# A change to a kernel

A Trainium2 kernel in raw Bass. Each change is traced through the code before it is run; then its result is given, and at the end why.

## The inputs

From the reference program:

~~~python
kernel_name = 'mk_recurrent_d2_jaxref_r8_03f8a8'
~~~

The reference program's inputs, by name, type and shape:

~~~text
L0_attn_x: float32 [8, 512, 128]
L0_attn_Wz: float32 [128, 128]
L0_attn_bz: float32 [128]
L0_attn_Wx: float32 [128, 128]
L0_attn_bx: float32 [128]
L0_attn_WB: float32 [128, 16]
L0_attn_bB: float32 [16]
L0_attn_WC: float32 [128, 16]
L0_attn_bC: float32 [16]
L0_attn_Wdt: float32 [128, 128]
L0_attn_bdt: float32 [128]
L0_attn_A_log: float32 [128, 16]
L0_attn_Wout: float32 [128, 128]
L0_attn_bout: float32 [128]
L0_ffn_router_w: float32 [8, 128]
L0_ffn_w1_w: float32 [8, 512, 128]
L0_ffn_w1_b: float32 [8, 512]
L0_ffn_w2_w: float32 [8, 128, 512]
L0_ffn_w2_b: float32 [8, 128]
L0_ffn_wg_w: float32 [8, 512, 128]
L0_ffn_wg_b: float32 [8, 512]
L1_attn_WQ: float32 [128, 128]
L1_attn_WK: float32 [128, 128]
L1_attn_WV: float32 [128, 128]
L1_ffn_w_ln1: float32 [128]
L1_ffn_Wq: float32 [128, 1024]
L1_ffn_Wkva: float32 [128, 48]
L1_ffn_Wkvb: float32 [16, 512]
L1_ffn_Wo: float32 [1024, 128]
L1_ffn_w_ln2: float32 [128]
L1_ffn_Wgate: float32 [128, 8]
L1_ffn_expert_bias: float32 [8]
L1_ffn_Wg: float32 [8, 128, 64]
L1_ffn_Wu: float32 [8, 128, 64]
L1_ffn_Wd: float32 [8, 64, 128]
L1_ffn_sWg: float32 [1, 128, 64]
L1_ffn_sWu: float32 [1, 128, 64]
L1_ffn_sWd: float32 [1, 64, 128]
~~~

## The kernel

This version passes the check below. Parts that the changes do not touch are left out, as marked.

~~~python
from contextlib import ExitStack
import numpy as np
import concourse.bass as bass
from concourse import mybir
ACT = mybir.ActivationFunctionType
ALU = mybir.AluOpType
AX = mybir.AxisListType
BF16 = mybir.dt.bfloat16
F32 = mybir.dt.float32
F32R = mybir.dt.float32r
I32 = mybir.dt.int32
U32 = mybir.dt.uint32
B, L, D, N = 8, 512, 128, 16
TB = L // 128
NT = B * TB
E0, F0 = 8, 512
TILE = 256
NTILE = 2 * B * L // TILE + E0 - 1
CLUMP = 3
FC = F0 // 128
H, DH, R, ROPE, NOPE = 16, 64, 16, 32, 32
E1, I1 = 8, 64
EPS = 1e-5
THETA = 100000.0
BIG = 1e30
TABLES = {ACT.Exp: ("exp",), ACT.Tanh: ("exp", "gelu"), ACT.Gelu: ("gelu",), ACT.Ln: ("ln",)}
SWITCH = 40.0
LAG = {"pe": 200.0, "dve": 150.0, "act": 150.0, "pool": 100.0, "sp": 2500.0}
class Step:
    func = None
    def __init__(self, lane, emit, after, ns, key, sem, inc, lag):
        self.lane, self.emit, self.ns, self.key = lane, emit, ns, key
        self.after = [a for a in after if a is not None]
        self.sem, self.inc, self.lag, self.value = sem, inc, lag, None
class Queues:
    def __init__(self, sems):
        self.sems, self.steps, self.key = sems, [], 0.0
    def add(self, lane, emit, after=(), ns=100.0, sem=None, lag=None):
        lag = lag or LAG[lane]
        s = Step(lane, emit, after, ns, (self.key, len(self.steps)), sem or self.sems[lane], 16 if sem else 1, lag)
        self.steps.append(s)
        return s
# ... lines 43 to 46 left out
        at = {lane: 0.0 for lane in lanes}
# ... lines 48 to 82 left out
    def emit(self, lane, eng):
        seen = {}
        for s in self.queue[lane]:
            need = {}
            for a in s.after:
                k = a.sem.name
                if a.value > seen.get(k, 0) and a.value > need.get(k, (0, None))[0]:
                    need[k] = (a.value, a.sem)
            for k, (value, sem) in need.items():
                eng.wait_ge(sem, value)
                seen[k] = value
            s.emit(eng).then_inc(s.sem, s.inc)
class Place:
    def __init__(self, nc):
        self.nc, self.at = nc, -(-nc.sbuf_base // 64) * 64
    def tensor(self, name, shape, dt=F32):
        size = 2 if dt == BF16 else 4
        for n in shape[1:]:
            size *= n
        t = self.nc.alloc_sbuf_tensor_at("t_" + name, list(shape), dt, offset=self.at)
        self.at += -(-size // 32) * 32
        assert self.at <= self.nc.sbuf_usable_end, (name, self.at)
        return t
class Ring:
    def __init__(self, bufs, after=()):
        self.bufs, self.i, self.last = list(bufs), 0, [tuple(after)] * len(bufs)
    def take(self):
        k = self.i % len(self.bufs)
        self.i += 1
        free = self.last[k]
        assert free is not None, "taken before it was handed back"
        self.last[k] = None
        return self.bufs[k], list(free), k
    def give(self, k, *steps):
        assert self.last[k] is None
        self.last[k] = steps
def host_constants():
# ... lines 120 to 135 left out
    keys[0:32], keys[64:96] = np.tile(cos, (2, 1)), np.tile(sin, (2, 1))
    cos, sin = np.repeat(cos, 8, 0), np.repeat(sin, 8, 0)
    first = np.tile(8.0 - np.arange(8, dtype=np.float32), (128, 1))
    keep = np.ones((128, 8, NT), np.float32)
    keep[:, :, 0] = 0
    start = np.tile(TILE * np.arange(NTILE, dtype=np.float32), (128, 1))
    half = np.zeros((128, 4, 128), np.float32)
# ... lines 143 to 151 left out
def col(width):
    out, at = {}, 0
    for name, n in width:
        out[name] = (at, at + n)
        at += n
    return out, at
CP, CP_N = col([("ident", 128), ("first", 8)])
CA, CA_N = col([("gather", 128), ("keep", 8 * NT), ("start", NTILE), ("spread", 1024)])
CQ, CQ_N = col([("cos", L), ("sin", L), ("keys", L), ("half", 512)])
CB, CB_N = col([("tri", 128), ("causal", 128), ("ident", 128)])
WA, WA_N = col([("z", 128), ("x", 128), ("dt", 128), ("B", 128), ("C", 128), ("router", 8)])
WQ, WQ_N = col([("rope", 512), ("key", 128)])
WM, WM_N = col([("g", 640), ("u", 640), ("gate", 8), ("v", 128)])
BV, BV_N = col([("z", 1), ("x", 1), ("B", 1), ("C", 1), ("dt", 1), ("A", 16), ("ln1", 1), ("ln2", 1)])
WF, WF_N = col([("out", 128), ("bout", 128)])
WG, WG_N = col([("qT", 128), ("kT", 128), ("down", 640), ("ebias", 8)])
GN = F0 + FC
UN = 2 * F0 + FC + D
def host_layout(x):
# ... lines 171 to 175 left out
    out["wa"] = cat(g("L0_attn_Wz"), g("L0_attn_Wx"), g("L0_attn_Wdt"), np.tile(wB, (1, 8)), np.tile(wC, (1, 8)),
                    g("L0_ffn_router_w").T)
    rep = lambda v: np.tile(v, 8).reshape(128, 1)
# ... lines 179 to 181 left out
    down = zero(5, 128, 128)
    down[:4] = g("L1_ffn_Wd").reshape(4, 128, 128)
    down[4, :64] = g("L1_ffn_sWd")[0]
    row = lambda v: np.tile(v.reshape(1, -1), (128, 1))
# ... lines 186 to 208 left out
def recurrent_moe_block(nc, a, dbg=None):
    ctx = ExitStack()
    place = Place(nc)
    sb = place.tensor
    sem = lambda name: ctx.enter_context(nc.semaphore(name))
    q = Queues({lane: sem("s_" + lane) for lane in ("sp", "pe", "act", "dve", "pool")})
    def cols(ap):
        n = 1
        for s in ap.shape[1:]:
            n *= s
        return n
    def act(out, in_, func, after=(), bias=None, scale=1.0):
        ns = 0.833 * cols(in_) + 90 + 90 * ((bias is not None) + (not isinstance(scale, float)))
        kw = {} if bias is None else {"bias": bias}
        s = q.add("act", lambda e: e.activation(out, in_, func, scale=scale, **kw), after, ns)
        s.func = func
        return s
    def tt(lane, out, x, y, op, after=()):
        ns = (cols(out) + 66) / 0.96 if lane == "dve" else 2.1 * cols(out) + 150
        return q.add(lane, lambda e: e.tensor_tensor(out, x, y, op), after, ns)
    def ts(lane, out, x, s1, s2, op0, op1=None, after=(), half=True):
        c = cols(out)
        ns = (c * (0.5 if half else 1) + 66 + 60 * (not isinstance(s1, float)) + 60 * isinstance(s2, bass.AP)) / 0.96 if lane == "dve" else 0.9 * c + 150
        kw = {} if op1 is None else {"op1": op1}
        return q.add(lane, lambda e: e.tensor_scalar(out, x, s1, s2, op0=op0, **kw), after, ns)
    def stt(out, x, s, y, op0, op1, after=()):
        return q.add("dve", lambda e: e.scalar_tensor_tensor(out, x, s, y, op0, op1), after, (cols(out) + 80) / 0.96)
    def copy(out, x, after=(), half=False):
        return q.add("dve", lambda e: e.tensor_copy(out, x), after, (cols(out) * (0.5 if half else 1) + 66) / 0.96)
    def reduce(out, x, op, after=()):
        return q.add("dve", lambda e: e.tensor_reduce(out, x, AX.X, op), after, (cols(x) + 66) / 0.96)
    def dma(out, in_, slot, after=(), ns=None, lag=2500.0):
        raw = lambda x: x.bitcast(F32) if x.dtype == F32R else x
        return q.add("sp", lambda e: e.dma_start(raw(out), raw(in_)), after, ns or 60.0, sem=slot, lag=lag)
    def memset(lane, ap, v, after=()):
        return q.add(lane, lambda e: e.memset(ap, v), after, 60 + cols(ap) * 0.8)
    def mm(parts, after=()):
# ... lines 246 to 254 left out
        def emit(e):
            for o, w, x, start, stop in parts:
                i = e.matmul(o, w, x, start=start, stop=stop, skip_group_check=True)
            return i
        return q.add("pe", emit, after, ns)
    def transposes(parts, after=()):
        def emit(e):
            for o, x, i in parts:
                r = e.transpose(o, x, i)
            return r
        return q.add("pe", emit, after, 110.0 * len(parts))
    def f(t):
        return t.bitcast(F32)
    def split(hi, lo, src, after, lo_lane="pool", hi_lane="act", lo_after=()):
        h = act(hi, src, ACT.Copy, after) if hi_lane == "act" else copy(hi, src, after)
        l = tt(lo_lane, lo, src, f(hi), ALU.subtract, [h, *lo_after])
        return h, l
    def three(out, w, x):
        (wh, wl), (xh, xl) = w, x
        return [(out, wh, xh), (out, wh, xl), (out, wl, xh)]
    def group(parts):
        n = len(parts)
        return [(o, w, x, i == 0, i == n - 1) for i, (o, w, x) in enumerate(parts)]
    X = sb("X", [128, NT, D])
    XN = sb("XN", [128, NT, D])
    S0 = XN
    cp = sb("cp", [128, CP_N])
    cb = sb("cb", [128, CB_N], BF16)
    bv = sb("bv", [128, BV_N])
    small = sb("small", [128, 24])
    mv = sb("mv", [128, NT, 2])
    ve = sb("ve", [128, NT])
    rstd = sb("rstd", [128, NT])
    region_w = place.at
    xnT_b = [(sb(f"xnTh{i}", [128, L], F32R), sb(f"xnTl{i}", [128, L], F32R)) for i in range(3)]
    stk_b = [[sb(f"stk{i}{j}", [128, L], F32R) for j in range(4)] for i in range(2)]
    hv_b = [[sb(f"hv{i}{j}", [128, L], F32R) for j in range(4)] for i in range(1)]
    region_p = place.at
    bc_b = [(sb(f"Brep{i}", [128, L]), sb(f"Crep{i}", [128, L])) for i in range(2)]
    thz_b = [sb(f"thz{i}", [128, L]) for i in range(2)]
    tmp_b = [sb(f"tmp{i}", [128, L]) for i in range(4)]
    region_a = place.at
    abar_b = [sb(f"abar{i}", [128, L]) for i in range(3)]
    xdb_b = [sb(f"xdb{i}", [128, L]) for i in range(4)]
    hc_b = [sb(f"hc{i}", [128, L]) for i in range(8)]
    ca = sb("ca", [128, CA_N - 1024])
    spread = sb("spread", [128, 1024], F32R)
    wf = sb("wf", [128, WF_N])
    wa_h, wa_l = sb("wa_h", [128, WA_N], F32R), sb("wa_l", [128, WA_N], F32R)
    wout = sb("wout", [128, 128])
    rw = sb("rw", [128, 8])
    ones_b = sb("ones_b", [128, 128], BF16)
    one8 = sb("one8", [128, 8])
    zt = sb("zt", [128, TILE])
    logit = sb("logit", [128, NT, 8])
    pick_t = sb("pick_t", [128, NT, 8])
    pick_t2 = sb("pick_t2", [128, NT, 8])
    pick_r = sb("pick_r", [128, NT])
    oh = [sb(f"oh{i}", [128, NT, 8]) for i in range(2)]
    mx = [sb(f"mx{i}", [128, NT]) for i in range(2)]
    gate = [sb(f"gate{i}", [128, NT]) for i in range(2)]
    slot_f = [sb(f"slot_f{i}", [128, NT]) for i in range(2)]
    slot_u = [sb(f"slot_u{i}", [128, NT], U32) for i in range(2)]
    hot = sb("hot", [128, NT * 8], BF16)
    tot = sb("tot", [128, 8 * NT])
    cum = sb("cum", [128, 8 * NT])
    pre = sb("pre", [128, NT, 8])
    small8 = sb("small8", [128, 24 + NTILE])
    small8i = sb("small8i", [128, 32], I32)
# ... lines 324 to 327 left out
    wu_b = [(i, sb(f"weu{i}", [128, UN])) for i in range(2)]
    xt_b = [(i, sb(f"xt{i}", [128, 2, 128])) for i in range(3)]
    xT_b = [sb(f"xT{i}", [128, TILE]) for i in range(2 * CLUMP + 1)]
    ge_b = [sb(f"ge{i}", [128, FC, TILE]) for i in range(2 * CLUMP)]
    hd_b = [sb(f"hd{i}", [128, FC, TILE]) for i in range(2)]
    yt_b = [(i, sb(f"yt{i}", [128, 2, 128])) for i in range(3)]
    place.at = region_a
    gt_b = [(i, [sb(f"gt{i}{j}", [128, D]) for j in range(8)]) for i in range(2)]
    mo_b = [sb(f"mo{i}", [128, TB, D]) for i in range(2)]
    th_b = [sb(f"th{i}", [128, TB, D]) for i in range(2)]
    region_r = place.at
    s_in = [sem(f"s_in{i}") for i in range(12)]
    xin = a["x"].rearrange("b (t p) d -> p b t d", p=128)
    xo = a["out"].rearrange("b (t p) d -> p b t d", p=128)
    ident = cp[:, CP["ident"][0]:CP["ident"][1]]
    CAc = lambda name, lo=0, hi=None: ca[:, CA[name][0] + lo:(CA[name][1] if hi is None else CA[name][0] + hi)]
    raw_wa, raw_sp, raw_cb = wu_b[0][1][:, :WA_N], wu_b[1][1][:, :1024], wg_b[0][1][:, :CB_N]
# ... lines 345 to 369 left out
    W = lambda name: (wa_h[:, WA[name][0]:WA[name][1]], wa_l[:, WA[name][0]:WA[name][1]])
    ps = [ctx.enter_context(nc.psum_tensor(f"ps{i}", [128, 512], F32)) for i in range(8)]
# ... lines 372 to 377 left out
    Xs = nc.dram_tensor("sorted_x", (NTILE * TILE, D), F32, kind="Internal").ap()
    Ys = nc.dram_tensor("sorted_y", (NTILE * TILE, D), F32, kind="Internal").ap()
    c_zt = memset("pool", zt[:, :], 0.0)
    s_zero = sem("s_zero")
    c_zero = dma(Xs.rearrange("(k p r) d -> p k (r d)", p=128, r=TILE // 128),
                 zt[:, :].unsqueeze(1).to_broadcast([128, NTILE, TILE]), s_zero, [c_zt], lag=15000)
    stat = Ring(stat_b)
    xnT = Ring(xnT_b)
    def layer_norm(b, dst, after, extra_after=()):
        st, free, k = stat.take()
        T = slice(TB * b, TB * (b + 1))
        last = []
        for t in range(TB):
            s1 = q.add("dve", lambda e, t=t: e.bn_stats(st[:, t, :], X[:, TB * b + t, :]), [*after, *free], 200)
            s2 = q.add("dve", lambda e, t=t: e.bn_aggr(mv[:, TB * b + t, :], st[:, t, :]), [s1, *extra_after], 100)
            last.append(s2)
        stat.give(k, *last)
        v = ts("dve", ve[:, T], mv[:, T, 1], EPS, None, ALU.add, after=[*last, *extra_after])
        r = q.add("pool", lambda e: e.tensor_tensor(rstd[:, T], ve[:, T], mhalf, ALU.pow), [v, c_mh, *extra_after], 1000)
        out = []
        for t in range(TB):
            k = TB * b + t
            out.append(ts("dve", dst[:, k, :], X[:, k, :], mv[:, k, 0:1], rstd[:, k:k + 1], ALU.subtract, ALU.mult, after=[r, *extra_after]))
        return out
    def transpose_split(src, b, after):
        p, pf, pk = misc.take()
        t = transposes([(p[:, 128 * i:128 * (i + 1)], src[:, TB * b + i, :], ident) for i in range(TB)], [*after, *pf, in_cp])
        (h, l), xf, xk = xnT.take()
        hi = act(h[:, :], p[:, :], ACT.Copy, [t, *xf])
        lo = tt("dve", l[:, :], p[:, :], f(h[:, :]), ALU.subtract, [hi, *xf])
        misc.give(pk, lo)
        return (h, l), [hi, lo], xk
    def project(w, x, after):
        p, pf, pk = misc.take()
        m = mm(group(three(p[:, :], w, (x[0][:, :], x[1][:, :]))), [*after, *pf])
        return p, m, pk
    s_w = [[sem(f"s_w{i}{j}") for j in range(8)] for i in range(2)]
    stacks = Ring(list(enumerate(stk_b)))
    halves = Ring(hv_b)
    bc_ring = Ring(bc_b)
    thz_ring = Ring(thz_b)
    tmp = Ring(tmp_b)
# ... lines 420 to 426 left out
        p, m, pk = project(W("dt"), x, after)
# ... lines 428 to 439 left out
        p, m, pk = project(W("x"), x, after)
# ... lines 441 to 455 left out
        p, m, pk = project(W("B"), x, after)
# ... lines 457 to 459 left out
        p, m, pk = project(W("C"), x, after)
# ... lines 461 to 464 left out
        p, m, pk = project(W("z"), x, after)
# ... lines 466 to 469 left out
    def ssm_groups(b, w):
        stk, stk_k, moves, Br, Cr, bk = (w[k] for k in ("stk", "stk_k", "moves", "Br", "Cr", "bk"))
        eB, eC, thz, zk, ez = (w[k] for k in ("eB", "eC", "thz", "zk", "ez"))
        y, yf, yk = r_y.take()
        last_u, last_x, last_h = [], [], []
        ymm = None
        for r in range(4):
            parts, need, keys = [], [], []
            for j in range(4):
                g = 4 * j + r
                sel = spread[:, 128 * (g % 8):128 * (g % 8 + 1)]
                pd, df, dk = r_dt.take()
                md = mm([(pd[:, :], sel, stk[g // 8][:, :], True, True)], [*moves[g // 8], sp_done, *df])
                ab_, af, ak = a_ring.take()
                ea = act(ab_[:, :], pd[:, :], ACT.Exp, [md, c_A, *af], scale=negA[:, g:g + 1])
                r_dt.give(dk, ea)
                pu, uf, uk = r_u.take()
                mu = mm([(pu[:, :], sel, stk[2 + g // 8][:, :], True, True)], [*moves[2 + g // 8], sp_done, *uf])
                last_u += [md, mu]
                xd, xf, xk = x_ring.take()
                ux = tt("dve", xd[:, :], pu[:, :], Br[:, :], ALU.mult, [mu, eB, *xf])
                r_u.give(uk, ux)
                last_x.append(ux)
                sc = q.add("dve", lambda e, a0=ab_, b0=xd: e.tensor_tensor_scan(b0[:, :], a0[:, :], b0[:, :], 0.0, ALU.mult, ALU.add),
                           [ea, ux], 602)
                a_ring.give(ak, sc)
                hc, cf_, ck = hc_ring.take()
                mc = tt("dve" if b < 2 else "pool", hc[:, :], xd[:, :], Cr[:, :], ALU.mult, [sc, eC, *cf_])
                x_ring.give(xk, mc)
                last_h.append(mc)
                parts.append((y[32 * j:32 * (j + 1), :], CAc("gather", 32 * r, 32 * (r + 1)), hc[:, :], r == 0, r == 3))
                need.append(mc)
                keys.append(ck)
            ymm = mm(parts, [*need, *yf, in_ca])
            for ck in keys:
                hc_ring.give(ck, ymm)
        stacks.give(stk_k, *last_u)
        bc_ring.give(bk, *last_x, *last_h)
        yz, gf, gk = tmp.take()
        g1 = stt(yz[:, :], thz[:, :], 1.0, y[:, :], ALU.add, ALU.mult, [ez, ymm, *gf])
        r_y.give(yk, g1)
        thz_ring.give(zk, g1)
        p, pf, pk = misc.take()
        mo = mm([(p[:, 128 * t:128 * (t + 1)], yz[:, 128 * t:128 * (t + 1)], wout[:, :], True, True) for t in range(TB)], [g1, c_wout, *pf])
        tmp.give(gk, mo)
        s = tt("dve", S0[:, TB * b:TB * (b + 1), :], p[:, :].rearrange("p (t d) -> p t d", t=TB),
               wf[:, WF["bout"][0]:WF["bout"][1]].unsqueeze(1).to_broadcast([128, TB, 128]), ALU.add, [mo, in_wf, *xn_free[b]])
        misc.give(pk, s)
        return s
    xn_done = []
    s0_done = []
# ... lines 521 to 526 left out
        p, pf, pk = r_ga.take()
# ... lines 528 to 531 left out
        p, pf, pk = r_ga.take()
# ... lines 533 to 537 left out
    def front(b):
        q.key = 33.0 * (b - 1) - 10
        x, xs, xk = transpose_split(XN, b, xn_done[b])
        xl, fronts[b] = ssm_front(b, x, [*xs, *wa_done])
        xnT.give(xk, *xl)
# ... lines 543 to 571 left out
        p, pf, pk = r_eo.take()
# ... lines 573 to 606 left out
    xt_ring, xT_ring, ge_ring, hd_ring, yt_ring = Ring(xt_b), Ring(xT_b), Ring(ge_b), Ring(hd_b), Ring(yt_b)
    def expert_weights(dst, src, slot, i, after):
        def load(e):
            r = e.value_load(texp_i[0:1, i:i + 1], min_val=0, max_val=E0 - 1)
            return e.dma_start(dst[:, :], src[bass.ds(r, 1), :, :].rearrange("e p n -> p (e n)"))
        return q.add("sp", load, after, 300.0, sem=slot, lag=4000.0)
# ... lines 613 to 615 left out
        (xk_, xt), xf, xr = xt_ring.take()
        lx = dma(xt[:, :, :], Xs[TILE * i:TILE * (i + 1), :].rearrange("(j p) d -> p j d", p=128), s_xt[xk_], [*scattered, *xf])
        p, pf, pk = r_eo.take()
# ... lines 619 to 649 left out
        p, pf, pk = r_eo.take()
# ... lines 651 to 655 left out
        (yk_, yt), yf, yr = yt_ring.take()
# ... lines 657 to 663 left out
    def moe(scattered, table):
        tiles, written = [], []
        def out(i):
            q.key = 66.0 + 6.0 * i
            written.append(moe_out(i, tiles[i], table))
        for i in range(NTILE):
            q.key = 60.0 + 6.0 * i
            tiles.append(moe_in(i, scattered, table))
            if i % CLUMP == CLUMP - 1 or i == NTILE - 1:
                clump = tiles[i - i % CLUMP:]
                ready = [e for t in clump for e in t["evs"]]
                for t in clump:
                    g = t["ge"][:, :, :].rearrange("p c n -> p (c n)")
                    t["gelu"] = act(g, g, ACT.Gelu, ready)
            if i >= CLUMP:
                out(i - CLUMP)
        for i in range(NTILE - CLUMP, NTILE):
            out(i)
        return written
    s_gt = [sem(f"s_gt{i}") for i in range(16)]
    def combine(b, written, slots, gates, s_done):
        (k, gt), gf, gk = gt_ring.take()
        mo, mf, mk = mo_ring.take()
        th, hf, hk = th_ring.take()
        last, reads = [], []
        for t in range(TB):
            n = TB * b + t
            got = []
            for i in range(2):
                got.append(q.add("pool", lambda e, i=i, t=t, n=n: e.indirect_dma_start(
                    out=gt[2 * t + i][:, :], out_offset=None, in_=Ys[:, :],
                    in_offset=bass.IndirectOffsetOnAxis(ap=slot_u[i][:, n:n + 1], axis=0)), [*written, *slots, *gf], 1000.0, sem=s_gt[8 * k + 2 * t + i], lag=2500.0))
            c = ts("dve", mo[:, t, :], gt[2 * t][:, :], gate[0][:, n:n + 1], None, ALU.mult, after=[got[0], *gates, *mf])
            d = stt(mo[:, t, :], gt[2 * t + 1][:, :], gate[1][:, n:n + 1], mo[:, t, :], ALU.mult, ALU.add, [c, got[1]])
            last.append(d)
        gt_ring.give(gk, *last)
        h = act(th[:, :, :], mo[:, :, :], ACT.Tanh, [*last, *hf], scale=0.5)
        T = slice(TB * b, TB * (b + 1))
        g = stt(mo[:, :, :], th[:, :, :], 1.0, mo[:, :, :], ALU.add, ALU.mult, [h])
        g2 = tt("dve", mo[:, :, :], mo[:, :, :], S0[:, T, :], ALU.mult, [g, s_done])
        g3 = stt(X[:, T, :], mo[:, :, :], 0.5, X[:, T, :], ALU.mult, ALU.add, [g2, *xn_done[b]])
        mo_ring.give(mk, g3)
        th_ring.give(hk, g)
        return g3
# ... lines 708 to 712 left out
    xn_free = [[] for _ in range(B)]
    for n in range(NT):
        for i in range(2):
            k = (2 * n + i) % 4
            q.key = -5.0 + n
            sc = q.add("pool", lambda e, i=i, n=n: e.indirect_dma_start(
                out=Xs[:, :], out_offset=bass.IndirectOffsetOnAxis(ap=slot_u[i][:, n:n + 1], axis=0),
                in_=XN[:, n, :], in_offset=None), [c_zero, slots[i], *xn_done[n // TB], at_sem.get(k)], 1000.0, sem=s_sc[k], lag=2500.0)
            at_sem[k] = sc
# ... lines 722 to 724 left out
    for b in range(B):
        if b + 1 < B:
            front(b + 1)
        q.key = 33.0 * b + 1
        s0_done.append(ssm_groups(b, fronts[b]))
    written = moe(scattered[-4:], table)
    gt_ring, mo_ring, th_ring = Ring(gt_b, s0_done), Ring(mo_b, s0_done), Ring(th_b, s0_done)
    x1_done = []
    for b in range(B):
        q.key = 300.0 + 20 * b
        x1_done.append(combine(b, written[-3:], slots, gates, s0_done[b]))
    place.at = region_w
    wq_h, wq_l = sb("wq_h", [128, WQ_N], F32R), sb("wq_l", [128, WQ_N], F32R)
    wl_h, wl_l = sb("wl_h", [128, H * R], F32R), sb("wl_l", [128, H * R], F32R)
    wm_h, wm_l = sb("wm_h", [128, WM_N], F32R), sb("wm_l", [128, WM_N], F32R)
    m1_h, m1_l = sb("m1_h", [128, 128], F32R), sb("m1_l", [128, 128], F32R)
    down = sb("down", [128, 5, 128])
    wvo = sb("wvo", [128, 2, 128])
    cq = sb("cq", [128, 3 * L])
    half = sb("half", [16, 512], F32R)
    ebias = sb("ebias", [128, 8])
    tail_w = place.at
    place.at = region_r
    raw_w = sb("raw_w", [128, WM_N])
    raw_g = sb("raw_g", [128, WG_N])
    raw_n = sb("raw_n", [128, 1280])
    raw_h = sb("raw_h", [128, 512])
    raw_q = sb("raw_q", [128, WQ_N])
    place.at = tail_w
    yT_b = [(sb(f"yTh{i}", [128, L], F32R), sb(f"yTl{i}", [128, L], F32R)) for i in range(3)]
    xr_b = [sb(f"xr{i}", [128, TB, D]) for i in range(2)]
    pk_b = [sb(f"pk{i}", [128, L], F32R) for i in range(6)]
    rt_b = [sb(f"rt{i}", [128, L]) for i in range(4)]
    qg_b = [sb(f"qg{i}", [128, 8, L], F32R) for i in range(3)]
    KH_b = [sb(f"KH{i}", [128, L], F32R) for i in range(2)]
    KL_b = [sb(f"KL{i}", [128, L], F32R) for i in range(2)]
    v1_b = [sb(f"v1{i}", [128, TB, 132]) for i in range(2)]
    vl_b = [sb(f"vl{i}", [128, TB, 32]) for i in range(2)]
    pt_b = [sb(f"pt{i}", [128, L]) for i in range(5)]
    qm_b = [(sb(f"qmh{i}", [128, L], F32R), sb(f"qml{i}", [128, L], F32R)) for i in range(1)]
    nm_b = [(sb(f"nmx{i}", [128, 16]), sb(f"nms{i}", [128, 32], F32R), sb(f"nmt{i}", [32, 128], F32R)) for i in range(3)]
    row_b = [sb(f"row{i}", [2, L], F32R) for i in range(2)]
    ones2 = sb("ones2", [2, 128], F32R)
    ysb_b = [sb(f"ysb{i}", [128, L]) for i in range(1)]
    yn_b = [sb(f"yn{i}", [128, TB, 128]) for i in range(1)]
    yf_b = [sb(f"yf{i}", [128, 2, L]) for i in range(1)]
    s1_b = [sb(f"s1{i}", [128, TB, D]) for i in range(2)]
    hm_b = [sb(f"hm{i}", [128, L]) for i in range(5)]
    cT_b = [sb(f"cT{i}", [16, L], F32R) for i in range(1)]
    rc_b = [sb(f"rc{i}", [128, 16]) for i in range(4)]
    rt8_b = [tuple(sb(f"rt8{i}{j}", [128, 32]) for j in range(5)) + (sb(f"rs8{i}", [128, 12]),) for i in range(1)]
    ch_b = [(sb(f"ch{i}", [128, 64], F32R),) for i in range(2)]
    wkr = sb("wkr", [128, NT])
    over = [*x1_done, *written[-3:]]
    in_wm = dma(raw_w[:, :], a["wm"], sem("s_b0"), over)
    in_wq = dma(raw_q[:, :], a["wq"], sem("s_b1"), over)
    in_wg = dma(raw_g[:, :], a["wg"], sem("s_b2"), over)
    in_wn = dma(raw_n[:, :], a["wn"], sem("s_b3"), over)
    in_cq = dma(cq[:, :], a["cq"][:, :3 * L], sem("s_b4"), over)
    in_hf = dma(raw_h[:, :], a["cq"][:, 3 * L:], sem("s_b5"), over)
    RT = slice(CB["ident"][0], CB["ident"][1])
    ident_b, causal = cb[:, CB["ident"][0]:CB["ident"][1]], cb[:, CB["causal"][0]:CB["causal"][1]]
    q.key = 399.0
    n_gu = WM["v"][0]
    w1_ = ts("dve", raw_w[:, :n_gu], raw_w[:, :n_gu], BVc("ln2"), None, ALU.mult, after=[in_wm])
    wm_done = split(wm_h[:, :], wm_l[:, :], raw_w[:, :], [w1_], lo_lane="dve")
    w2_ = ts("dve", raw_q[:, :512], raw_q[:, :512], BVc("ln1"), 0.125, ALU.mult, ALU.mult, after=[in_wq])
    w3_ = ts("dve", raw_q[:, 512:], raw_q[:, 512:], BVc("ln1"), None, ALU.mult, after=[in_wq])
    k0 = 512
    w4_ = ts("dve", raw_q[:, k0 + 64:k0 + 80], raw_q[:, k0 + 64:k0 + 80], -1.0, None, ALU.mult, after=[w3_])
    wq_done = split(wq_h[:, :], wq_l[:, :], raw_q[:, :], [w2_, w3_, w4_], lo_lane="dve")
    p, pf, pk = misc.take()
    m = mm([(p[:, 64 * g:64 * (g + 1)], raw_n[:, 128 * g:128 * (g + 1)], raw_n[:, 512 + 64 * g:512 + 64 * (g + 1)], True, True) for g in range(4)], [in_wn, *pf])
    w5_ = ts("dve", raw_n[:, 0:256].rearrange("p (j r h) -> p j h r", j=2, r=R), p[:, 0:256].rearrange("p (j h r) -> p j h r", j=2, r=R), BVc("ln1"), 0.125, ALU.mult, ALU.mult, after=[m], half=False)
    wl_done = split(wl_h[:, :], wl_l[:, :], raw_n[:, 0:256], [w5_], lo_lane="dve")
    misc.give(pk, w5_)
    p, pf, pk = misc.take()
    m = mm([(p[64 * (g % 2):64 * (g % 2 + 1), 128 * (g // 2):128 * (g // 2 + 1)], raw_n[:, 512 + 64 * g:512 + 64 * (g + 1)],
             raw_n[:, 768 + 128 * g:768 + 128 * (g + 1)], True, True) for g in range(4)], [in_wn, *pf])
    wvo_done = copy(wvo[:, :, :], p[:, 0:256].rearrange("p (j c) -> p j c", j=2), [m])
    misc.give(pk, wvo_done)
    G = lambda name: raw_g[:, WG[name][0]:WG[name][1]]
    p, pf, pk = misc.take()
    m = mm([(p[:, 0:128], G("qT"), G("kT"), True, True)], [in_wg, *pf])
    w6_ = ts("dve", raw_g[:, 0:128], p[:, 0:128], float(D) ** -0.5, None, ALU.mult, after=[m], half=False)
    m1_done = split(m1_h[:, :], m1_l[:, :], raw_g[:, 0:128], [w6_], lo_lane="dve")
    misc.give(pk, w6_)
    dn_done = ts("dve", down[:, :, :], G("down").rearrange("p (i c) -> p i c", i=5), 0.5, None, ALU.mult, after=[in_wg])
    eb_done = copy(ebias[:, :], G("ebias"), [in_wg])
    hf_done = copy(half[:, :], raw_h[0:16, :], [in_hf])
    o2_done = memset("dve", f(ones2[:, :]), 1.0, over)
    prep = [*wm_done, *wq_done, *wl_done, wvo_done, *m1_done, dn_done, eb_done, hf_done, o2_done, in_cq]
    kone, vone = [], []
    for i in range(2):
        kone.append(memset("dve", f(KH_b[i][96:98, :]), 1.0, [*over, *prep]))
        vone.append(memset("dve", vl_b[i][:, :, 16:32], 1.0, [*over, *prep]))
        vone.append(memset("dve", v1_b[i][:, :, 128:132], 1.0, [*over, *prep]))
    R_ = lambda bufs: Ring(bufs, [*over, *prep])
    yT, xr_r, pk_r, rt_r, qg_r = R_(yT_b), R_(xr_b), R_(pk_b), R_(rt_b), R_(list(enumerate(qg_b)))
    K_r, v_r, pt_r, qm_r = R_(list(enumerate(zip(KH_b, KL_b)))), R_(list(zip(v1_b, vl_b))), R_(pt_b), R_(qm_b)
    nm_r, row_r, ysb_r, yn_r, yf_r = R_(list(enumerate(nm_b))), R_(list(enumerate(row_b))), R_(ysb_b), R_(yn_b), R_(yf_b)
    s1_r, hm_r, cT_r, wk_r, rc_r, rt8_r, ch_r = R_(s1_b), R_(hm_b), R_(cT_b), rt_r, R_(rc_b), R_(rt8_b), R_(ch_b)
    every = [*over, *prep]
    misc = Ring(ps[0:3], every)
    sm_r = Ring(ps[3:5], every)
    st_r = Ring(ps[5:7], every)
    y_r = Ring(ps[7:8], every)
    s_qg = [[sem(f"s_qg{i}{j}") for j in range(6)] for i in range(4)]
    s_K = [[sem(f"s_K{i}{j}") for j in range(4)] for i in range(2)]
    s_nm = [sem(f"s_nm{i}") for i in range(3)]
    s_row = [sem(f"s_row{i}") for i in range(2)]
    def tsplit(src, b, after):
        p, pf, pk = misc.take()
        t = transposes([(p[:, 128 * i:128 * (i + 1)], src[:, i, :], ident) for i in range(TB)], [*after, *pf, in_cp])
        (h, l), xf, xk = yT.take()
        hi = act(h[:, :], p[:, :], ACT.Copy, [t, *xf])
        lo = tt("dve", l[:, :], p[:, :], f(h[:, :]), ALU.subtract, [hi, *xf])
        misc.give(pk, lo)
        return (h, l), [hi, lo], xk, t
    def proj(w, x, after):
        p, pf, pk = misc.take()
        m = mm(group(three(p[:, :], w, (x[0][:, :], x[1][:, :]))), [*after, *pf])
        return p, m, pk
    def head_part(b):
        st = {}
        T = slice(TB * b, TB * (b + 1))
        base = [x1_done[b], *prep, *xn_done[b]]
        nd = layer_norm(b, XN, base)
        st["xn"] = nd
        sc = wkr[:, TB * b:TB * (b + 1)]
        a1 = tt("dve", sc, rstd[:, T], rstd[:, T], ALU.mult, [*nd])
        a2 = tt("dve", sc, sc, mv[:, T, 1], ALU.mult, [a1])
        a3 = ts("dve", sc, sc, EPS, None, ALU.add, after=[a2])
        a4 = q.add("pool", lambda e: e.tensor_tensor(sc, sc, mhalf, ALU.pow), [a3, c_mh], 1000)
        xr, rf, rk = xr_r.take()
        rs = [ts("dve", xr[:, t, :], XN[:, TB * b + t, :], wkr[:, TB * b + t:TB * b + t + 1], None, ALU.mult, after=[a4, nd[t], *rf]) for t in range(TB)]
        x, xs, xk, st["xt"] = tsplit(XN[:, T, :], b, nd)
        st["rs"] = rs
        p, m, pk = proj((m1_h[:, :], m1_l[:, :]), x, [*xs, *m1_done])
        st["qmm"] = m
        (qh, ql), qf, qk = qm_r.take()
        e1 = act(qh[:, :], p[:, :], ACT.Copy, [m, *qf])
        e2 = tt("dve", ql[:, :], p[:, :], f(qh[:, :]), ALU.subtract, [e1, *qf])
        misc.give(pk, e2)
        st["qm"] = (qh, ql, [e1, e2], qk)
        (v1, vl), vf, vk = v_r.take()
        p, pf, pk = misc.take()
        vh_, vl_ = wm_h[:, WM["v"][0]:WM["v"][1]], wm_l[:, WM["v"][0]:WM["v"][1]]
        parts = []
        for t in range(TB):
            sl = slice(128 * t, 128 * (t + 1))
            parts += group([(p[:, sl], x[0][:, sl], vh_), (p[:, sl], x[0][:, sl], vl_), (p[:, sl], x[1][:, sl], vh_)])
        m = st["vm"] = mm(parts, [*xs, *wm_done, *pf])
        ev = act(v1[:, :, 0:128], p[:, :].rearrange("p (t d) -> p t d", t=TB), ACT.Copy, [m, *vf, *vone])
        misc.give(pk, ev)
        st["x"] = (x, xs, xk)
        xr_x, rs_, rk_, tr = tsplit(xr[:, :, :], b, rs)
        xr_r.give(rk, tr)
        st["xr"] = (xr_x, rs_, rk_)
        p, m, pk = proj((wq_h[:, 512:640], wq_l[:, 512:640]), xr_x, [*rs_, *wq_done])
        st["qlast"] = [m]
        (kh, kf, kk), (kl, kf2, kk2) = pk_r.take(), pk_r.take()
        t1, f1, k1 = rt_r.take()
        t2, f2, k2 = rt_r.take()
        c, s_ = cq[:, 2 * L:3 * L], cq[:, 2 * L:3 * L]
        b1 = tt("dve", t1[0:32, :], p[0:32, :], c[0:32, :], ALU.mult, [m, *f1])
        b2 = tt("dve", t2[0:32, :], p[64:96, :], s_[64:96, :], ALU.mult, [m, *f2])
# ... lines 892 to 894 left out
        b5 = act(kh[0:64, :], t1[0:64, :], ACT.Copy, [b3, b4, *kf])
        b6 = tt("dve", kl[0:64, :], t1[0:64, :], f(kh[0:64, :]), ALU.subtract, [b5, *kf2])
        rt_r.give(k1, b6)
        rt_r.give(k2, b3)
        (ki, (KH, KL)), Kf, Kk = K_r.take()
        kd = []
        for j, (dst, src, dep) in enumerate(((KH, kh, b5), (KL, kl, b6))):
# ... lines 902 to 906 left out
        p, pf, pk = misc.take()
# ... lines 908 to 940 left out
        p, m, pk = proj((wl_h[:, 128 * j:128 * (j + 1)], wl_l[:, 128 * j:128 * (j + 1)]), x, [*xs, *wl_done])
# ... lines 942 to 947 left out
        (gi, qg), gf, gk = qg_r.take()
# ... lines 949 to 955 left out
        return dict(qg=qg, loaded=ds, k=gk, free=gf, used=[])
    def max_bank(parts, mask, out, view, after):
        p, pf, pk = sm_r.take()
        n = len(parts)
        lst = [(mask(p), ident_b, causal_rep(mask(p)), True, False)]
        lst += [(o(p), w, x, False, i == n - 1) for i, (o, w, x) in enumerate(parts)]
        m = mm(lst, [*after, *pf, cb_done])
        r = q.add("dve", lambda e: e.tensor_reduce(out, view(p), AX.X, ALU.max, negate=True), [m], (cols(view(p)) + 66) / 0.96)
        sm_r.give(pk, r)
        return m, r
    def causal_rep(like):
        n = len(like.shape)
        return causal if n == 2 else causal.unsqueeze(1).to_broadcast([128, like.shape[1], 128])
    def maxima(b, st, Q, g4):
        KH, KL, kd, _ = st["K"]
        qg = Q["qg"]
        (ni, (nmx, nms, nmt)), nf, nk = nm_r.take()
# ... lines 973 to 990 left out
        return d
    def finish_max(rs, nmx, nms, nmt, heads):
        n = TB * heads
        h = copy(nms[:, 0:n], nmx[:, 0:n], rs)
        l = tt("dve", nms[:, n:2 * n], nmx[:, 0:n], f(nms[:, 0:n]), ALU.subtract, [h])
        p, pf, pk = misc.take()
        t = transposes([(p[0:2 * n, 0:128], f(nms[:, 0:2 * n]), ident)], [h, l, *pf])
        c = act(nmt[0:2 * n, :], p[0:2 * n, 0:128], ACT.Copy, [t])
        misc.give(pk, c)
        return c, t
    def attend(b, st, Q, g4, rows):
        KH, KL, kd, _ = st["K"]
        qg = Q["qg"]
        v1, vl, ev, el, _ = st["v"]
        y, yf, yk = y_r.take()
# ... lines 1006 to 1028 left out
        ysb, sf, sk = ysb_r.take()
        e = act(ysb[:, :], y[:, :], ACT.Copy, [m, *sf])
        y_r.give(yk, e)
        p, pf, pk = misc.take()
# ... lines 1033 to 1036 left out
        yn, yfree, _ = st["yn"]
        pv = p[:, :].rearrange("p (q h r) -> p q h r", q=TB, h=4)
        rc, cf_, ck = rc_r.take()
# ... lines 1040 to 1045 left out
    def latents_back(b, st, j, norms):
        yn, _, yk = st["yn"]
        p, pf, pk = misc.take()
        t = transposes([(p[:, 128 * i:128 * (i + 1)], yn[:, i, :], ident) for i in range(TB)], [*norms, *pf])
        yn_r.give(yk, t)
        if j == 0:
            st["yf"] = yf_r.take()
        yf, ff, _ = st["yf"]
        c = act(yf[:, j, :], p[:, :], ACT.Copy, [t, *ff])
        misc.give(pk, c)
        st.setdefault("yfd", []).append(c)
# ... lines 1057 to 1059 left out
        v1, vl, ev, el, vk = st["v"]
        (ni, (nmx, nms, nmt)), nf, nk = nm_r.take()
# ... lines 1062 to 1071 left out
        (ri, row), rf, rk = row_r.take()
# ... lines 1073 to 1091 left out
        s1, sf, sk = s1_r.take()
# ... lines 1093 to 1112 left out
    def tail_part(b, st, single_out):
        T = slice(TB * b, TB * (b + 1))
        x = XN[:, T, :]
        yf, _, yk = st["yf"]
        p, pf, pk = misc.take()
        parts = []
        for t in range(TB):
            sl = slice(128 * t, 128 * (t + 1))
            parts += group([(p[:, sl], yf[:, j, sl], wvo[:, j, :]) for j in range(2)])
        m = mm(parts, [*st["yfd"], wvo_done, *pf])
        yf_r.give(yk, m)
        x2 = tt("dve", x, p[:, :].rearrange("p (t d) -> p t d", t=TB), x, ALU.add, [m, st["xt"], *st["rs"]])
        misc.give(pk, x2)
        ms, sf, sk = rc_r.take()
        wk, wf__, wkk = wk_r.take()
        sq = [q.add("act", lambda e, t=t: e.activation(wk[:, 128 * t:128 * (t + 1)], x[:, t, :], ACT.Square, accum_out=ms[:, t:t + 1]), [x2, *sf, *wf__], 300) for t in range(TB)]
        wk_r.give(wkk, *sq)
        a1 = ts("dve", ms[:, 0:4], ms[:, 0:4], 1.0 / D, EPS, ALU.mult, ALU.add, after=sq)
        a2 = q.add("pool", lambda e: e.tensor_tensor(ms[:, 0:4], ms[:, 0:4], mhalf, ALU.pow), [a1, c_mh], 1000)
        xr, rf, rk = xr_r.take()
        rs = [ts("dve", xr[:, t, :], x[:, t, :], ms[:, t:t + 1], None, ALU.mult, after=[a2, x2, *rf]) for t in range(TB)]
        rc_r.give(sk, *rs)
        xT_, xs, xk, tr = tsplit(xr[:, :, :], b, rs)
        xr_r.give(rk, tr)
        p, pf, pk = misc.take()
        gh, gl = wm_h[:, WM["gate"][0]:WM["gate"][1]], wm_l[:, WM["gate"][0]:WM["gate"][1]]
        parts = []
        for t in range(TB):
            o, sl = p[:, 8 * t:8 * (t + 1)], slice(128 * t, 128 * (t + 1))
            parts += group([(o, xT_[0][:, sl], gh), (o, xT_[1][:, sl], gh), (o, xT_[0][:, sl], gl), (o, xT_[1][:, sl], gl)])
        mr = mm(parts, [*xs, *wm_done, *pf])
        (lg, o1, o2, t1, cm, sm), gf, gk = rt8_r.take()
        v3 = lambda t: t[:, :].rearrange("p (t e) -> p t e", e=8)
        l1 = tt("dve", v3(lg), p[:, 0:8 * TB].rearrange("p (t e) -> p t e", e=8), ebias[:, :].unsqueeze(1).to_broadcast([128, TB, 8]), ALU.add, [mr, eb_done, *gf])
        misc.give(pk, l1)
        m1, m2, r_ = sm[:, 0:4], sm[:, 4:8], sm[:, 8:12]
        done = pick(v3(lg), v3(o1), v3(o2), m1, m2, v3(t1), r_, cp[:, CP["first"][0]:CP["first"][1]], [l1, *gf], TB, v3(cm))
        d = tt("dve", m2, m2, m1, ALU.subtract, done)
        e = act(m2, m2, ACT.Exp, [d])
        s = ts("dve", m1, m2, 1.0, None, ALU.add, after=[e, d])
        r = q.add("dve", lambda v: v.reciprocal(m1, m1), [s], 120)
        g2 = tt("dve", m2, m2, m1, ALU.mult, [r])
# ... lines 1155 to 1158 left out
        (ch,), cf_, ck = ch_r.take()
# ... lines 1160 to 1163 left out
        p, pf, pk = misc.take()
        t_ = transposes([(p[0:16, 128 * t:128 * (t + 1)], f(ch[:, 16 * t:16 * (t + 1)]), ident) for t in range(TB)], [c4, c5, *pf])
        ch_r.give(ck, t_)
        cT, tf, tk = cT_r.take()
# ... lines 1168 to 1191 left out
        p, pf, pk = misc.take()
# ... lines 1193 to 1208 left out
        s1, sd, sk1, _ = single_out
# ... lines 1210 to 1217 left out
    def stage_a(i):
        b, j = divmod(i, 2)
        if j == 0:
            q.key = 400.0 + 60 * b
            state[b] = head_part(b)
        q.key = 400.0 + 60 * b + 30 * j
        Qs[i] = query_pair(b, state[b], j)
        if j == 1:
            yT.give(state[b]["xr"][2], *state[b]["qlast"])
    def stage_b(i):
        b, j = divmod(i, 2)
        q.key = 420.0 + 60 * b + 30 * j
        rowd[i] = [maxima(b, state[b], Qs[i], g4) for g4 in range(2)]
        if j == 0:
            state[b]["single"] = single(b, state[b])
    def stage_c(i):
        b, j = divmod(i, 2)
        q.key = 440.0 + 60 * b + 30 * j
        st = state[b]
        norms = [attend(b, st, Qs[i], g4, rowd[i][g4]) for g4 in range(2)]
        qg_r.give(Qs[i]["k"], *Qs[i]["used"])
        latents_back(b, st, j, norms)
        if j == 1:
            so = st["single"]
            K_r.give(st["K"][3], *Qs[i - 1]["used"], *Qs[i]["used"])
            v_r.give(st["v"][4], *norms, *so[3])
            stores.append(tail_part(b, st, so))
# ... lines 1245 to 1254 left out
        def _(e):
            q.emit("sp", e)
            last = {}
            for s in q.queue["sp"] + q.queue["pool"]:
                if s.inc == 16:
                    last[s.sem.name] = s
            for s in last.values():
                e.wait_ge(s.sem, s.value)
        @block.tensor
        def _(e):
            q.emit("pe", e)
        @block.scalar
        def _(e):
            q.emit("act", e)
        @block.vector
        def _(e):
            q.emit("dve", e)
        @block.gpsimd
        def _(e):
            q.emit("pool", e)
    ctx.close()
    return q
def kernel(**inputs):
    import concourse.bacc as bacc
    from concourse.bass_utils import run_bass_kernel_spmd
    nc = bacc.Bacc("TRN2", target_bir_lowering=False, num_devices=1)
    arrays = {**host_layout(inputs), **host_constants()}
    args = {n: nc.dram_tensor(n, v.shape, mybir.dt.from_np(v.dtype), kind="ExternalInput").ap() for n, v in arrays.items()}
    args["out"] = nc.dram_tensor("out_0_dram", (B, L, D), F32, kind="ExternalOutput").ap()
    recurrent_moe_block(nc, args)
    r = run_bass_kernel_spmd(nc, [arrays], core_ids=[0])
    return r.results[0]["out_0_dram"]
~~~

## The check

Each version is built for the chip and then run in the instruction-level simulator with its race detector on. The run must end, and the outputs must be finite and agree with the reference within bounds. A version can fail by a data race, a semaphore race, a deadlock, NaN or inf, wrong values, a read of memory that it has not written, or a refusal by the build. The simulator fills memory that was never written with NaN and refuses most reads of bytes that still belong to an earlier tile.

## Change 1, to the kernel above

~~~diff
--- before.py
+++ after.py
@@ -285,18 +285,18 @@
     mv = sb("mv", [128, NT, 2])
     ve = sb("ve", [128, NT])
     rstd = sb("rstd", [128, NT])
+    shift = sb("shift", [128, NT])
     region_w = place.at
     xnT_b = [(sb(f"xnTh{i}", [128, L], F32R), sb(f"xnTl{i}", [128, L], F32R)) for i in range(3)]
     stk_b = [[sb(f"stk{i}{j}", [128, L], F32R) for j in range(4)] for i in range(2)]
     hv_b = [[sb(f"hv{i}{j}", [128, L], F32R) for j in range(4)] for i in range(1)]
-    region_p = place.at
     bc_b = [(sb(f"Brep{i}", [128, L]), sb(f"Crep{i}", [128, L])) for i in range(2)]
     thz_b = [sb(f"thz{i}", [128, L]) for i in range(2)]
     tmp_b = [sb(f"tmp{i}", [128, L]) for i in range(4)]
-    region_a = place.at
     abar_b = [sb(f"abar{i}", [128, L]) for i in range(3)]
     xdb_b = [sb(f"xdb{i}", [128, L]) for i in range(4)]
     hc_b = [sb(f"hc{i}", [128, L]) for i in range(8)]
+    end_ssm = place.at
     ca = sb("ca", [128, CA_N - 1024])
     spread = sb("spread", [128, 1024], F32R)
     wf = sb("wf", [128, WF_N])
@@ -331,11 +331,54 @@
     ge_b = [sb(f"ge{i}", [128, FC, TILE]) for i in range(2 * CLUMP)]
     hd_b = [sb(f"hd{i}", [128, FC, TILE]) for i in range(2)]
     yt_b = [(i, sb(f"yt{i}", [128, 2, 128])) for i in range(3)]
-    place.at = region_a
+    place.at = region_w
+    wq_h, wq_l = sb("wq_h", [128, WQ_N], F32R), sb("wq_l", [128, WQ_N], F32R)
+    wl_h, wl_l = sb("wl_h", [128, H * R], F32R), sb("wl_l", [128, H * R], F32R)
+    wm_h, wm_l = sb("wm_h", [128, WM_N], F32R), sb("wm_l", [128, WM_N], F32R)
+    m1_h, m1_l = sb("m1_h", [128, 128], F32R), sb("m1_l", [128, 128], F32R)
+    down = sb("down", [128, 5, 128])
+    wvo = sb("wvo", [128, 2, 128])
+    cq = sb("cq", [128, 3 * L])
+    half = sb("half", [16, 512], F32R)
+    ebias = sb("ebias", [128, 8])
+    tail_w = place.at
+    raw_w = sb("raw_w", [128, WM_N])
+    raw_g = sb("raw_g", [128, WG_N])
+    raw_n = sb("raw_n", [128, 1280])
+    raw_h = sb("raw_h", [128, 512])
+    raw_q = sb("raw_q", [128, WQ_N])
+    end_raw, place.at = place.at, tail_w
+    assert end_raw <= end_ssm
+    yT_b = [(sb(f"yTh{i}", [128, L], F32R), sb(f"yTl{i}", [128, L], F32R)) for i in range(3)]
+    xr_b = [sb(f"xr{i}", [128, TB, D]) for i in range(2)]
+    pk_b = [sb(f"pk{i}", [128, L], F32R) for i in range(6)]
+    rt_b = [sb(f"rt{i}", [128, L]) for i in range(4)]
+    qg_b = [sb(f"qg{i}", [128, 8, L], F32R) for i in range(3)]
+    end_q, place.at = place.at, place.at - 4 * 8 * L
     gt_b = [(i, [sb(f"gt{i}{j}", [128, D]) for j in range(8)]) for i in range(2)]
     mo_b = [sb(f"mo{i}", [128, TB, D]) for i in range(2)]
     th_b = [sb(f"th{i}", [128, TB, D]) for i in range(2)]
-    region_r = place.at
+    assert place.at <= end_q
+    place.at = end_q
+    KH_b = [sb(f"KH{i}", [128, L], F32R) for i in range(2)]
+    KL_b = [sb(f"KL{i}", [128, L], F32R) for i in range(2)]
+    v1_b = [sb(f"v1{i}", [128, TB, 132]) for i in range(2)]
+    vl_b = [sb(f"vl{i}", [128, TB, 32]) for i in range(2)]
+    pt_b = [sb(f"pt{i}", [128, L]) for i in range(5)]
+    qm_b = [(sb(f"qmh{i}", [128, L], F32R), sb(f"qml{i}", [128, L], F32R)) for i in range(1)]
+    nm_b = [(sb(f"nmx{i}", [128, 16]), sb(f"nms{i}", [128, 32], F32R), sb(f"nmt{i}", [32, 128], F32R)) for i in range(3)]
+    row_b = [sb(f"row{i}", [2, L], F32R) for i in range(2)]
+    ones2 = sb("ones2", [2, 128], F32R)
+    ysb_b = [sb(f"ysb{i}", [128, L]) for i in range(1)]
+    yn_b = [sb(f"yn{i}", [128, TB, 128]) for i in range(1)]
+    yf_b = [sb(f"yf{i}", [128, 2, L]) for i in range(1)]
+    s1_b = [sb(f"s1{i}", [128, TB, D]) for i in range(2)]
+    hm_b = [sb(f"hm{i}", [128, L]) for i in range(5)]
+    cT_b = [sb(f"cT{i}", [16, L], F32R) for i in range(1)]
+    rc_b = [sb(f"rc{i}", [128, 16]) for i in range(4)]
+    rt8_b = [tuple(sb(f"rt8{i}{j}", [128, 32]) for j in range(5)) + (sb(f"rs8{i}", [128, 12]),) for i in range(1)]
+    ch_b = [(sb(f"ch{i}", [128, 64], F32R),) for i in range(2)]
+    wkr = ve
     s_in = [sem(f"s_in{i}") for i in range(12)]
     xin = a["x"].rearrange("b (t p) d -> p b t d", p=128)
     xo = a["out"].rearrange("b (t p) d -> p b t d", p=128)
@@ -394,10 +437,11 @@
         stat.give(k, *last)
         v = ts("dve", ve[:, T], mv[:, T, 1], EPS, None, ALU.add, after=[*last, *extra_after])
         r = q.add("pool", lambda e: e.tensor_tensor(rstd[:, T], ve[:, T], mhalf, ALU.pow), [v, c_mh, *extra_after], 1000)
+        n = stt(shift[:, T], mv[:, T, 0], -1.0, rstd[:, T], ALU.mult, ALU.mult, [r, *extra_after])
         out = []
         for t in range(TB):
             k = TB * b + t
-            out.append(ts("dve", dst[:, k, :], X[:, k, :], mv[:, k, 0:1], rstd[:, k:k + 1], ALU.subtract, ALU.mult, after=[r, *extra_after]))
+            out.append(act(dst[:, k, :], X[:, k, :], ACT.Identity, [n, *extra_after], bias=shift[:, k:k + 1], scale=rstd[:, k:k + 1]))
         return out
     def transpose_split(src, b, after):
         p, pf, pk = misc.take()
@@ -728,54 +772,13 @@
         q.key = 33.0 * b + 1
         s0_done.append(ssm_groups(b, fronts[b]))
     written = moe(scattered[-4:], table)
-    gt_ring, mo_ring, th_ring = Ring(gt_b, s0_done), Ring(mo_b, s0_done), Ring(th_b, s0_done)
+    moe_done = [*written[-3:], *s0_done]
+    gt_ring, mo_ring, th_ring = Ring(gt_b, moe_done), Ring(mo_b, moe_done), Ring(th_b, moe_done)
     x1_done = []
     for b in range(B):
         q.key = 300.0 + 20 * b
         x1_done.append(combine(b, written[-3:], slots, gates, s0_done[b]))
-    place.at = region_w
-    wq_h, wq_l = sb("wq_h", [128, WQ_N], F32R), sb("wq_l", [128, WQ_N], F32R)
-    wl_h, wl_l = sb("wl_h", [128, H * R], F32R), sb("wl_l", [128, H * R], F32R)
-    wm_h, wm_l = sb("wm_h", [128, WM_N], F32R), sb("wm_l", [128, WM_N], F32R)
-    m1_h, m1_l = sb("m1_h", [128, 128], F32R), sb("m1_l", [128, 128], F32R)
-    down = sb("down", [128, 5, 128])
-    wvo = sb("wvo", [128, 2, 128])
-    cq = sb("cq", [128, 3 * L])
-    half = sb("half", [16, 512], F32R)
-    ebias = sb("ebias", [128, 8])
-    tail_w = place.at
-    place.at = region_r
-    raw_w = sb("raw_w", [128, WM_N])
-    raw_g = sb("raw_g", [128, WG_N])
-    raw_n = sb("raw_n", [128, 1280])
-    raw_h = sb("raw_h", [128, 512])
-    raw_q = sb("raw_q", [128, WQ_N])
-    place.at = tail_w
-    yT_b = [(sb(f"yTh{i}", [128, L], F32R), sb(f"yTl{i}", [128, L], F32R)) for i in range(3)]
-    xr_b = [sb(f"xr{i}", [128, TB, D]) for i in range(2)]
-    pk_b = [sb(f"pk{i}", [128, L], F32R) for i in range(6)]
-    rt_b = [sb(f"rt{i}", [128, L]) for i in range(4)]
-    qg_b = [sb(f"qg{i}", [128, 8, L], F32R) for i in range(3)]
-    KH_b = [sb(f"KH{i}", [128, L], F32R) for i in range(2)]
-    KL_b = [sb(f"KL{i}", [128, L], F32R) for i in range(2)]
-    v1_b = [sb(f"v1{i}", [128, TB, 132]) for i in range(2)]
-    vl_b = [sb(f"vl{i}", [128, TB, 32]) for i in range(2)]
-    pt_b = [sb(f"pt{i}", [128, L]) for i in range(5)]
-    qm_b = [(sb(f"qmh{i}", [128, L], F32R), sb(f"qml{i}", [128, L], F32R)) for i in range(1)]
-    nm_b = [(sb(f"nmx{i}", [128, 16]), sb(f"nms{i}", [128, 32], F32R), sb(f"nmt{i}", [32, 128], F32R)) for i in range(3)]
-    row_b = [sb(f"row{i}", [2, L], F32R) for i in range(2)]
-    ones2 = sb("ones2", [2, 128], F32R)
-    ysb_b = [sb(f"ysb{i}", [128, L]) for i in range(1)]
-    yn_b = [sb(f"yn{i}", [128, TB, 128]) for i in range(1)]
-    yf_b = [sb(f"yf{i}", [128, 2, L]) for i in range(1)]
-    s1_b = [sb(f"s1{i}", [128, TB, D]) for i in range(2)]
-    hm_b = [sb(f"hm{i}", [128, L]) for i in range(5)]
-    cT_b = [sb(f"cT{i}", [16, L], F32R) for i in range(1)]
-    rc_b = [sb(f"rc{i}", [128, 16]) for i in range(4)]
-    rt8_b = [tuple(sb(f"rt8{i}{j}", [128, 32]) for j in range(5)) + (sb(f"rs8{i}", [128, 12]),) for i in range(1)]
-    ch_b = [(sb(f"ch{i}", [128, 64], F32R),) for i in range(2)]
-    wkr = sb("wkr", [128, NT])
-    over = [*x1_done, *written[-3:]]
+    over = s0_done
     in_wm = dma(raw_w[:, :], a["wm"], sem("s_b0"), over)
     in_wq = dma(raw_q[:, :], a["wq"], sem("s_b1"), over)
     in_wg = dma(raw_g[:, :], a["wg"], sem("s_b2"), over)
@@ -812,19 +815,20 @@
     dn_done = ts("dve", down[:, :, :], G("down").rearrange("p (i c) -> p i c", i=5), 0.5, None, ALU.mult, after=[in_wg])
     eb_done = copy(ebias[:, :], G("ebias"), [in_wg])
     hf_done = copy(half[:, :], raw_h[0:16, :], [in_hf])
-    o2_done = memset("dve", f(ones2[:, :]), 1.0, over)
-    prep = [*wm_done, *wq_done, *wl_done, wvo_done, *m1_done, dn_done, eb_done, hf_done, o2_done, in_cq]
+    prep = [*wm_done, *wq_done, *wl_done, wvo_done, *m1_done, dn_done, eb_done, hf_done, in_cq]
+    every = [*moe_done, *prep]
+    o2_done = memset("dve", f(ones2[:, :]), 1.0, every)
     kone, vone = [], []
     for i in range(2):
-        kone.append(memset("dve", f(KH_b[i][96:98, :]), 1.0, [*over, *prep]))
-        vone.append(memset("dve", vl_b[i][:, :, 16:32], 1.0, [*over, *prep]))
-        vone.append(memset("dve", v1_b[i][:, :, 128:132], 1.0, [*over, *prep]))
-    R_ = lambda bufs: Ring(bufs, [*over, *prep])
+        kone.append(memset("dve", f(KH_b[i][96:98, :]), 1.0, every))
+        vone.append(memset("dve", vl_b[i][:, :, 16:32], 1.0, every))
+        vone.append(memset("dve", v1_b[i][:, :, 128:132], 1.0, every))
+    R_ = lambda bufs: Ring(bufs, every)
     yT, xr_r, pk_r, rt_r, qg_r = R_(yT_b), R_(xr_b), R_(pk_b), R_(rt_b), R_(list(enumerate(qg_b)))
     K_r, v_r, pt_r, qm_r = R_(list(enumerate(zip(KH_b, KL_b)))), R_(list(zip(v1_b, vl_b))), R_(pt_b), R_(qm_b)
     nm_r, row_r, ysb_r, yn_r, yf_r = R_(list(enumerate(nm_b))), R_(list(enumerate(row_b))), R_(ysb_b), R_(yn_b), R_(yf_b)
     s1_r, hm_r, cT_r, wk_r, rc_r, rt8_r, ch_r = R_(s1_b), R_(hm_b), R_(cT_b), rt_r, R_(rc_b), R_(rt8_b), R_(ch_b)
-    every = [*over, *prep]
+    qg_r.last[2] = (*every, *x1_done)
     misc = Ring(ps[0:3], every)
     sm_r = Ring(ps[3:5], every)
     st_r = Ring(ps[5:7], every)
~~~

### Trace

1. The diff, in order.
- `shift = sb("shift", [128, NT])` adds 128 bytes before `region_w`.
- `region_p` and `region_a` go; `end_ssm` is taken after `hc_b`.
- Tail weights, raw staging and tail buffers are allocated earlier, from `region_w`. The raw buffers now sit at `tail_w`, where the first tail rings also sit. `gt_b`, `mo_b`, `th_b` move from `region_a` into the last 16384 bytes before `end_q`. `wkr = ve`.
- `layer_norm` gains an stt for `shift` and applies the norm on ScalarE.
- The gather rings wait for `moe_done`; `over = s0_done`.
- `every` is formed earlier and guards the memsets and rings; `qg_r.last[2]` adds `x1_done`.

2. New norm. `shift = (mean * -1) * rstd`, then `Identity(rstd * X + shift)`, which equals `(X - mean) * rstd`. Scale and bias are `[128,1]` pointer operands, a form the Trainium skill gives for ACTIVATE. The stt waits on `r`, and each activation waits on `n`. `r` waits on `v`, which waits on the bn steps, so the tail's `base` waits are carried transitively. Is `shift` written before it is read? Yes: same slice `T`, closed by `[n, *extra_after]`. How `order` treats `Identity`, absent from `TABLES`, is left out; `Copy` is absent from it as well.

3. `wkr = ve`. Pool reads `ve[:, T]` in `r`; `a1` overwrites that slice waiting on `*nd`, and each `nd` waits on `n`, which waits on `r`. Closed.

4. Byte map from `region_w` = 0, SSM part. `xnT_b` 6 x 2048 = 12288; `stk_b` 16384, to 28672; `hv_b` 8192, to 36864; `bc_b` 8192, to 45056; `thz_b` 4096, to 49152; `tmp_b` 8192, to 57344; `abar_b` 6144, `xdb_b` 8192, `hc_b` 16384, to 88064 = `end_ssm`.

5. Tail weights. `wq` 2 x 2560, `wl` 2 x 1024, `wm` 2 x 5664, `m1` 2 x 512, `down` 2560, `wvo` 1024, `cq` 6144, `half` 2048, `ebias` 32: total 31328 = `tail_w`. Raw: 5664 + 3616 + 5120 + 2048 + 2560 = 19008, ending at 50336. `assert end_raw <= end_ssm` holds (50336 against 88064). Raw loads and prep therefore cover only the SSM front buffers. `over = s0_done` orders them after all eight `ssm_groups`, whose final add follows `mo`, `g1`, `ymm` and the `mc` steps. The printed stack, B/C and scan readers are thus covered. How the readers of `xnT` lead to these steps is in left-out lines.

6. Tail rings. From 31328: `yT` 12288, `xr` 4096, `pk` 12288, `rt` 8192, to 68192. `qg` is 16384 each: 68192, 84576, 100960, ending at `end_q` = 117344. Stepping back `4 * 8 * L` = 16384 gives 100960, exactly `qg_b[2]`. `gt_b` takes 2 x 8 x 512 = 8192, `mo_b` 4096, `th_b` 4096: total 16384, and the assert holds with equality. `qg_r.last[2] = (*every, *x1_done)` closes the overlap with the third `qg` slot. KH and later buffers do not share bytes with the gather buffers.

7. Which older buffers lie in 100960..117344? They are printed contiguously after `end_ssm`: `ca` 423 floats rounds to 1696, to 89760; `spread` 4096, to 93856; `wf` 1024, to 94880; `wa` 2 x 2592, to 100064; `wout` 512, to 100576; `rw` 32, `ones_b` 256, `one8` 32, to 100896; `zt` 1024, to 101920; `logit` 1024, `pick_t` 1024, `pick_t2` 1024, to 104992; `pick_r` 128, to 105120; `oh` 2048, to 107168; `mx` 256, to 107424. Next come `gate[0]` 107424..107552, `gate[1]` to 107680, `slot_f` to 107936, `slot_u[0]` to 108064 and `slot_u[1]` to 108192.
The left-out allocations follow `small8i`, so they cannot move these. Bytes of `gate` and `slot_u` lie inside the gather area.

8. Are these still live? `combine` reads `slot_u[i][:, n:n + 1]` for each gather and `gate[0][:, n:n + 1]`, `gate[1][:, n:n + 1]` for each block, up to n = 31. In the old layout the gather area ran from 57344 to 73728, over `abar`, `xdb` and part of `hc`, clear of them. The new wait `moe_done` covers MoE and SSM users only; nothing in it covers combine's own later reads.

9. Run it. `gt0` is 100960..105056: `combine(0)` overwrites `logit` and scratch, not the gates. Its `mo0` at 109152 covers routing temporaries, and `moe_done` waits for the MoE. `gt1` is 105056..109152, in 512-byte pieces: `gt1[4]` 107104..107616, `gt1[5]` 107616..108128, `gt1[6]` 108128..108640.
In `combine(1)` (b=1, k=1), t=2 i=0 writes `gt1[4]`, covering all of `gate[0]` and half of `gate[1]`. t=2 i=1 writes `gt1[5]`, covering the rest of `gate[1]`, all of `slot_f`, `slot_u[0]` and half of `slot_u[1]`. t=3 i=0 writes `gt1[6]`, covering the remainder.

10. Does anything order these writes against reads? The t=2 gather waits on `[*written, *slots, *gf]`; the first trip through `gt1` has `gf` = `moe_done`. DVE's `c` for t=0 and t=1, in `combine(0)` as well as `combine(1)`, reads `gate[0]` and, of the gathers, waits only on its own. The t=2 gather does not wait on those reads, and the pool queue can run ahead, so this is an unordered write against reads. Likewise, t=3's gather reads `slot_u[0][:, 7:8]` while t=2's `gt1[5]` write may be in flight: both wait on the same list, neither on the other. The Trainium skill states that DMAs on one queue or engine are not ordered in completion and that only the completion semaphore gives that order. Nothing closes it.

11. Even under a kind timing, `combine(1)` at t=2 waits for `gt1[4]` and then multiplies by `gate[0]`, now expert output. `combine(2)` would use `slot_u` words holding float bits as row indices, which could go out of bounds. Those consequences come after the unordered pair.

12. Remaining places. `o2_done`, `kone` and `vone` wait on `every`. Prep uses the old `misc` ring with its take/give waits, and the rebuilt PSUM rings wait on `every`, which includes `moe_done`. Growth is 128 bytes for `shift`, offset by removing the separate `wkr`. No refusal appears.

13. Weighing: the overlap of `gt_b[1]` with `gate` and `slot_u` is certain by layout. Its first expression should be the unordered gather writes against DVE gate reads and the next gathers' index reads. A bad index or wrong values rank behind. The race detector is expected to report a data race in the combine phase.

Verdict before the run: it fails with a data race (chance of passing: 5 in 100).

### Result

The version read memory that it had not written, or went out of bounds.

~~~text
RuntimeError: Attempt to read data for sbuf tensor t_gate1_121 (id: 78) accessed memory that's potentially conflicting with
  - t_gt14_212 (line 102, 
~~~

## Trying a fix

Step 9 found it: `t_gt14` is `gt1[4]`, bytes 107104..107616, and `t_gate1` is `gate[1]`, 107552..107680; the message is cut after that first entry. The gather area needs bytes holding neither `gate` nor `slot_u`; both sit inside `qg_b[2]`, whose `x1_done` wait must remain.

~~~diff
--- before.py
+++ after.py
@@ -355,5 +355,5 @@
     rt_b = [sb(f"rt{i}", [128, L]) for i in range(4)]
     qg_b = [sb(f"qg{i}", [128, 8, L], F32R) for i in range(3)]
-    end_q, place.at = place.at, place.at - 4 * 8 * L
+    end_q, place.at = place.at, place.at - 2 * 4 * 8 * L
     gt_b = [(i, [sb(f"gt{i}{j}", [128, D]) for j in range(8)]) for i in range(2)]
     mo_b = [sb(f"mo{i}", [128, TB, D]) for i in range(2)]
@@ -829,5 +829,5 @@
     nm_r, row_r, ysb_r, yn_r, yf_r = R_(list(enumerate(nm_b))), R_(list(enumerate(row_b))), R_(ysb_b), R_(yn_b), R_(yf_b)
     s1_r, hm_r, cT_r, wk_r, rc_r, rt8_r, ch_r = R_(s1_b), R_(hm_b), R_(cT_b), rt_r, R_(rc_b), R_(rt8_b), R_(ch_b)
-    qg_r.last[2] = (*every, *x1_done)
+    qg_r.last[1] = qg_r.last[2] = (*every, *x1_done)
     misc = Ring(ps[0:3], every)
     sm_r = Ring(ps[3:5], every)
~~~

The gather area becomes 84576..100960, exactly `qg_b[1]`, over SSM buffers, weights, constants and 64 bytes of `zt`, with no gate or slot among them. Both `qg` slots wait for `x1_done`, so neither gathers nor gates are overwritten early. SBUF does not grow. `x1_done` needs no tail step, so no wait cycle appears. A second fault could hide in left-out PSUM rings, now that preparation and MoE can run at the same time; that is the main risk. Chance of passing: 77 in 100.

The patched version passed the check.

The run confirms that the gather area can lie over `qg_b[1]` once that slot waits for `x1_done`; the patched version was not run on a chip. The patch cures the fault and gives up any overlap of the second `qg` slot's first use with combine. The PSUM risk in the forecast rested on left-out lines. `assert place.at <= end_q` is now too loose: it would let the gather area grow over `gate` and `slot_u`.

## Why change 1 failed

Deciding rule: overlaid storage needs its old contents dead before the first overwrite. Lifetimes come from the code; the refusal comes from the check's text. Before the change the gather area sat at `region_a`, 57344..73728, clear of `gate` and `slot_u`.

A chip would be harmed (not run): `c` at b=1, t=2 waits for `got[0]`, then reads a `gate[0]` that this gather overwrote.

The trace in hindsight. Steps 7 to 9 found the overlap with the right bytes. The wrong place is the kind of failure in step 13 and in the verdict: both expect a data race report, and the run ended in a refused read. The check's text says the simulator refuses most reads of bytes that still belong to an earlier tile.

Step 10's unordered pairs are real, but which access comes first depends on the schedule. The message names `gate[1]`, which `c` does not read; its printed reader is `d`, which follows the `c` of its own `t`. A `c` that ran after the `gt1[4]` write would have met that write in `gate[0]` first. So, as far as the printed readers go, the refused read is inferred to be a `d` whose `c` ran before the write, which makes it one more read unordered against the write. Of the gate reads, step 10 named only those of `gate[0]`. Step 11 held a fault that no schedule avoids: at b=1, t=2, `c` has `after=[got[0], *gates, *mf]`, so its `gate[0]` read is ordered after the overwrite. That read of another tile's data is no race, and it made a failure certain, though an unordered read could be refused before it. Step 11 expected wrong values or bad indices there instead of a refusal.

The race of step 10, including the `slot_u` reads, rests on the same overlap, and the patched version does not have it.

To carry over. When scratch buffers are overlaid on an older region by address, list every old tensor in those bytes and compare its last read with the first overwrite, including reads made by the very stage that fills the scratch. If such a read is ordered after the overwrite, with no rewrite of the old tensor in between, and is of the kind that the simulator refuses (most are), the failure is certain without any race. If it is unordered, it can be refused when it happens to come after the overwrite, so a race report is not the only form the failure can take.
